# Moving the squared kv products to the Scalar engine and giving GpSimd a third attention term in the first group's blocks 1 to 3

A Trainium2 kernel in raw Bass, reviewed for correctness before it was run.

## The reference

~~~python
import numpy as np
import jax
import jax.numpy as jnp
def _softmax(x, axis=-1):
    return jax.nn.softmax(x, axis=axis)
def _gelu(x):
    return jax.nn.gelu(x, approximate=True)
def _silu(x):
    return jax.nn.silu(x)
def _sigmoid(x):
    return jax.nn.sigmoid(x)
def _layernorm(x, axis=-1, eps=1e-05):
    m = jnp.mean(x, axis=axis, keepdims=True)
    v = jnp.var(x, axis=axis, keepdims=True)
    return (x - m) / jnp.sqrt(v + eps)
def _scatter_add(tgt, idx, src, axis=0):
    return tgt.at[idx].add(src)
def _segment_sum(src, seg, n):
    return jax.ops.segment_sum(src, seg, n)
kernel_name = 'mk_xattn_ffn_d1_seqx_r8_4abb95'
def setup_inputs(seed: int=0):
    np.random.seed(seed)
    _w = jnp.asarray
    def _rec_inputs():
        import jax
        import jax.numpy as jnp
        _rk = jax.random.key(seed)
        x = 0.0003765 + 1 * jax.random.normal(jax.random.fold_in(_rk, 1), (8, 128, 256), jnp.float32)
        _lenS = 128 - jax.random.randint(jax.random.fold_in(_rk, 7), (8,), 0, max(1, 128 // 4) + 1, jnp.int32)
        _lenS2 = 128 - jax.random.randint(jax.random.fold_in(_rk, 8), (8,), 0, max(1, 128 // 4) + 1, jnp.int32)
        _ctx_2048P = jax.random.normal(jax.random.fold_in(_rk, 11), (8, 16, 256), jnp.float32)
        _ctx_2048c = jax.random.dirichlet(jax.random.fold_in(_rk, 511), 0.3 * jnp.ones((16,), jnp.float32), (8, 128))
        _ctx_2048t = jnp.einsum('bsk,bkd->bsd', _ctx_2048c, _ctx_2048P)
        _ctx_2048t = _ctx_2048t * jax.lax.rsqrt(jnp.mean(jnp.square(_ctx_2048t)) + 1e-12) * 0.953939
        ctx_2048 = -0.000292821 + 1.00034 * (_ctx_2048t + 0.3 * jax.random.normal(jax.random.fold_in(_rk, 611), (8, 128, 256), jnp.float32))
        return (x, ctx_2048)
    x, ctx_2048 = _rec_inputs()
    def _L0_xattn_setup():
        import jax, jax.numpy as jnp
        import numpy as np
        key = jax.random.key(seed)
        k1, k2, k3, k4, k5 = jax.random.split(key, 5)
        B, D_MODEL, L = (2, 128, 256)
        HEAD_DIM = 8
        H = D_MODEL // HEAD_DIM
        return {'k': jax.random.normal(k1, (B, D_MODEL, L), dtype=jnp.float32), 'v': jax.random.normal(k2, (B, D_MODEL, L), dtype=jnp.float32), 'q': jax.random.normal(k3, (B, D_MODEL, L), dtype=jnp.float32), 'ssm_kernel': jax.random.normal(k4, (H, L), dtype=jnp.float32), 'D': jax.random.normal(k5, (H,), dtype=jnp.float32), 'head_dim': HEAD_DIM}
    _L0_xattn_all = _L0_xattn_setup()
    _L0_xattn_in = {k: v for k, v in _L0_xattn_all.items() if k in ('ssm_kernel', 'D')}
    del _L0_xattn_all
    def _L0_ffn_setup():
        import jax, jax.numpy as jnp
        import numpy as np
        H, F, E, K = (256, 128, 16, 4)
        ROUTED_SCALE = 1.0
        key = jax.random.key(seed)
        ks = jax.random.split(key, 9)
        s = 0.02
        return {'x': jax.random.normal(ks[0], (4, 64, H), jnp.float32), 'router_w': jax.random.normal(ks[1], (E, H), jnp.float32) * s, 'router_bias': jnp.zeros((E,), jnp.float32), 'expert_gate_w': jax.random.normal(ks[2], (E, F, H), jnp.float32) * s, 'expert_up_w': jax.random.normal(ks[3], (E, F, H), jnp.float32) * s, 'expert_down_w': jax.random.normal(ks[4], (E, H, F), jnp.float32) * s, 'shared_gate_w': jax.random.normal(ks[5], (F, H), jnp.float32) * s, 'shared_up_w': jax.random.normal(ks[6], (F, H), jnp.float32) * s, 'shared_down_w': jax.random.normal(ks[7], (H, F), jnp.float32) * s}
    _L0_ffn_all = _L0_ffn_setup()
    _L0_ffn_in = {k: v for k, v in _L0_ffn_all.items() if k in ('router_w', 'router_bias', 'expert_gate_w', 'expert_up_w', 'expert_down_w', 'shared_gate_w', 'shared_up_w', 'shared_down_w')}
    del _L0_ffn_all
    return {'x': x, 'ctx_2048': ctx_2048, 'L0_xattn_ssm_kernel': _L0_xattn_in['ssm_kernel'], 'L0_xattn_D': _L0_xattn_in['D'], 'L0_ffn_router_w': _L0_ffn_in['router_w'], 'L0_ffn_router_bias': _L0_ffn_in['router_bias'], 'L0_ffn_expert_gate_w': _L0_ffn_in['expert_gate_w'], 'L0_ffn_expert_up_w': _L0_ffn_in['expert_up_w'], 'L0_ffn_expert_down_w': _L0_ffn_in['expert_down_w'], 'L0_ffn_shared_gate_w': _L0_ffn_in['shared_gate_w'], 'L0_ffn_shared_up_w': _L0_ffn_in['shared_up_w'], 'L0_ffn_shared_down_w': _L0_ffn_in['shared_down_w']}
def reference(x, ctx_2048, L0_xattn_ssm_kernel, L0_xattn_D, L0_ffn_router_w, L0_ffn_router_bias, L0_ffn_expert_gate_w, L0_ffn_expert_up_w, L0_ffn_expert_down_w, L0_ffn_shared_gate_w, L0_ffn_shared_up_w, L0_ffn_shared_down_w):
    import jax
    import jax.numpy as jnp
    def _L0_xattn_ref(k, v, q, ssm_kernel, D, head_dim):
        import jax, jax.numpy as jnp
        import numpy as np
        B, HD, L = k.shape
        H = HD // head_dim
        fft_size = 2 * L
        k_ = k.reshape(B, H, head_dim, L)
        v_ = v.reshape(B, H, head_dim, L)
        q_ = q.reshape(B, H, head_dim, L)
        kv = jnp.einsum('bhil,bhjl->bijhl', k_, v_)
        kv_f = jnp.fft.rfft(kv, n=fft_size)
        kernel_f = jnp.fft.rfft(ssm_kernel, n=fft_size)
        y = jnp.fft.irfft(kv_f * kernel_f, n=fft_size)[..., :L]
        out = y + kv * D[None, None, None, :, None]
        out = jnp.einsum('bijhl,bhil->bjhl', out, q_)
        out = jnp.transpose(out, (0, 2, 1, 3)).reshape(B, H * head_dim, L)
        return out.astype(k.dtype)
    def _L0_ffn_ref(x, router_w, router_bias, expert_gate_w, expert_up_w, expert_down_w, shared_gate_w, shared_up_w, shared_down_w):
        import jax, jax.numpy as jnp
        import numpy as np
        H, F, E, K = (256, 128, 16, 4)
        ROUTED_SCALE = 1.0
        orig_shape = x.shape
        h = x.reshape(-1, orig_shape[-1])
        T = h.shape[0]
        logits = h @ router_w.T
        scores = jax.nn.sigmoid(logits)
        choice = scores + router_bias[None, :]
        _, topk_idx = jax.lax.top_k(choice, K)
        topk_w = jnp.take_along_axis(scores, topk_idx, axis=1)
        topk_w = topk_w / (topk_w.sum(-1, keepdims=True) + 1e-20)
        topk_w = topk_w * ROUTED_SCALE
        comb = jnp.zeros((T, E), h.dtype).at[jnp.arange(T)[:, None], topk_idx].set(topk_w)
        g = jnp.einsum('th,efh->tef', h, expert_gate_w)
        u = jnp.einsum('th,efh->tef', h, expert_up_w)
        a = jax.nn.silu(g) * u
        routed = jnp.einsum('tef,te,ehf->th', a, comb, expert_down_w)
        shared = jax.nn.silu(h @ shared_gate_w.T) * (h @ shared_up_w.T) @ shared_down_w.T
        return (routed + shared).reshape(orig_shape)
    x = x + _L0_xattn_ref(ctx_2048, ctx_2048, _layernorm(x, axis=-1), L0_xattn_ssm_kernel, L0_xattn_D, 8)
    x = x + _L0_ffn_ref(_layernorm(x, axis=-1), L0_ffn_router_w, L0_ffn_router_bias, L0_ffn_expert_gate_w, L0_ffn_expert_up_w, L0_ffn_expert_down_w, L0_ffn_shared_gate_w, L0_ffn_shared_up_w, L0_ffn_shared_down_w)
    return x
_drawn_inputs = setup_inputs
def setup_inputs(seed=0):
    import zlib
    import numpy as np
    out = dict(_drawn_inputs(seed))
    spreads = {'L0_ffn_router_bias': (0.0, 0.8)}
    factors = {'L0_ffn_router_w': 8.0,
     'L0_ffn_expert_gate_w': 8.0,
     'L0_ffn_expert_up_w': 8.0,
     'L0_ffn_expert_down_w': 8.0,
     'L0_ffn_shared_gate_w': 8.0,
     'L0_ffn_shared_up_w': 8.0,
     'L0_ffn_shared_down_w': 8.0}
    for name, (base, spread) in spreads.items():
        noise = np.random.default_rng([zlib.crc32(name.encode()), seed]).standard_normal(out[name].shape)
        drawn = base * np.exp(spread * noise) if base else spread * noise
        out[name] = jnp.asarray(drawn.astype(out[name].dtype))
    for name, factor in factors.items():
        out[name] = (out[name] * factor).astype(out[name].dtype)
    return out
~~~

## The kernel before

This version passed the check below.

Parts that the change does not touch are left out, as marked.

~~~python
from contextlib import ExitStack
import concourse.bass as bass
from concourse import mybir
from concourse.alu_op_type import AluOpType as ALU
F32 = mybir.dt.float32
F32R = mybir.dt.float32r
ACT = mybir.ActivationFunctionType
AX_X = mybir.AxisListType.X
P = 128
B = 8
L = 256
CH = L // P
HEADS = 16
HD = 8
PAIRS = HD * (HD + 1) // 2
E = 16
TOPK = 4
F = 128
WE = 6 * P
GU = 4 * P
GROUPS = [4, 4]
NG = len(GROUPS)
NBM = max(GROUPS)
B0 = [sum(GROUPS[:g]) for g in range(NG)]
STEPS = E + 1
HB = 4
BLOCKS = HEADS // HB
POOL_TERMS = 2
WARM_UP = 44
KVJ = 2
KV0 = 4
BC = HB * HD
ROWS = (STEPS - 2) // 3
LOOP_E = 3
AFTER = 2 + LOOP_E * BLOCKS
RING = 3
EPS = 1e-5
SENT = -3.0e38
TAKEN = -1.0e38
SCW = E + TOPK
PAIR_AT = [sum(HD - e for e in range(d)) for d in range(HD)]
def build(nc, kpad, dskip, d_rows, ctx_t, x_nat, x_t, w_all, router_t, bias_rows, out_t):
    with ExitStack() as ctx:
        def sb(name, shape, dt=F32):
            return ctx.enter_context(nc.sbuf_tensor(name, shape, dt))
        def sem(name):
            return ctx.enter_context(nc.semaphore(name))
        krow = sb("krow", [HEADS, P + L])
        drow = sb("drow", [HEADS, 1])
        ctxT = sb("ctxT", [P, B * CH, P])
        xnat = sb("xnat", [P, B, L])
        x1T = sb("x1T", [P, B * CH, P])
        toep = sb("toep", [P, HEADS * L])
        toep_w = sb("toep_w", [P, HB, L])
        W = NBM * CH * PAIRS
        ZW = NBM * CH * BC
        kv = sb("kv", [P, 2, HB, W])
        Y = sb("Y", [P, 2, HB, W])
        Z = sb("Z", [P, 2, HD, ZW])
# ... lines 60 to 64 left out
        NTM = NBM * P
# ... lines 66 to 98 left out
        acc = [ctx.enter_context(nc.psum_tensor(f"acc{c}", [P, 512], F32)) for c in range(CH)]
        G = ctx.enter_context(nc.psum_tensor("G", [P, 512], F32))
        U = ctx.enter_context(nc.psum_tensor("U", [P, 512], F32))
        CB = ctx.enter_context(nc.psum_tensor("CB", [P, 512], F32))
        C = [ctx.enter_context(nc.psum_tensor(f"C{i}", [P, 512], F32)) for i in range(3)]
        cw_dram = nc.dram_tensor("combine_rows", (NG, E, NTM), F32, kind="Internal")
        toep_dram = nc.dram_tensor("toep_rows", (HEADS, P + L), F32, kind="Internal")
        s_k = sem("kernel_rows_loaded")
        s_kd = sem("kernel_rows_with_d")
        s_kout = sem("kernel_rows_stored")
        s_toep0 = sem("toeplitz_block0_loaded")
        s_toep1 = sem("toeplitz_block1_loaded")
        s_toep = sem("toeplitz_rest_loaded")
        s_ddiag = sem("d_diagonals_ready")
        s_tdiag = sem("toeplitz_block0_with_d")
        s_ctx = [sem(f"ctx_loaded{g}") for g in range(NG)]
        s_x = [sem(f"x_loaded{g}") for g in range(NG)]
        s_xT = [sem(f"xT_loaded{g}") for g in range(NG)]
        s_dcol = sem("d_loaded")
        s_router = sem("router_loaded")
        s_bias = sem("bias_loaded")
        s_w = [sem(f"weights_loaded{i}") for i in range(3)]
        s_const = sem("constants_ready")
        s_cstep = sem("constants_step")
        s_cinit = sem("combine_buffers_filled")
        s_chain = sem("vector_chain")
        s_rhi = sem("router_hi")
        s_rlo = sem("router_lo")
        s_var = sem("variances_ready")
        s_rstd = sem("rstd_ready")
        s_nb = sem("norm_bias_ready")
        s_norm = sem("rows_normalised")
        s_qn = sem("query_rows_normalised")
        s_qtp = sem("queries_transposed")
        s_q = sem("queries_ready")
        s_q1 = sem("queries_second_half_ready")
        s_kv0 = sem("kv_block0_vector_part")
        s_kv = sem("kv_ready")
        s_tw = sem("block_toeplitz_ready")
        s_conv = sem("heads_convolved")
        s_y = sem("heads_evacuated")
        s_terms = sem("terms_formed")
        s_pterms = sem("pool_terms_formed")
        s_zp = sem("pool_terms_added")
        s_sum = sem("terms_sum_step")
        s_x1 = sem("attention_added")
        s_xn = sem("x1_transposed")
        s_htp = sem("h_transposed")
        s_hh = sem("h_hi")
        s_hl = sem("h_lo")
        s_lg = sem("logits_ready")
        s_sc = sem("scores_ready")
        s_cx = sem("combine_ready")
        s_ctp = sem("combine_transposed")
        s_comb = sem("combine_in_place")
        s_wgh = sem("gate_up_hi")
        s_wgl = sem("gate_up_lo")
        s_wdh = sem("down_hi")
        s_wdl = sem("down_lo")
        s_sel = sem("select_ready")
        s_spr = sem("combine_spread")
        s_cwt = sem("combine_rows_ready")
        s_cst = sem("combine_rows_stored")
        s_cw = [sem(f"combine_row_on_all_partitions{r}") for r in range(RING)]
        s_g = sem("gate_ready")
        s_u = sem("up_ready")
        s_silu = sem("silu_ready")
        s_t = sem("weighted_silu_ready")
        s_a = sem("act_ready")
        s_ah = sem("act_hi")
# ... lines 169 to 174 left out
        block = ctx.enter_context(nc.Block())
        def gsl(g):
            return slice(B0[g] * CH, (B0[g] + GROUPS[g]) * CH)
        def lncols(i):
            return (4 * i, NBM) if i < 2 else (6 + i, 1) if i < 6 else (12, NBM)
        def wcols(s, first, n):
            return wraw[:, bass.ds(s * WE + first, n)]
        def toeplitz_rows(rows, h0, h1):
            return bass.AP(rows.tensor, rows.offset + h0 * (P + L) + 1, [[1, P], [P + L, h1 - h0], [1, L]])
# ... lines 184 to 195 left out
        def cw_all(r):
            return xnat[:, 2 * r:2 * r + 2, :].rearrange("p b l -> p (b l)")
        x1_first = x1T[:, gsl(0), :].rearrange("p (k c) n -> p k c n", c=CH)
        def result_part(t, g, c):
            return t[:, gsl(g), :].rearrange("p (a c) n -> p c a n", c=CH)[:, c]
        def query_half(g, a):
            return qT[:, gsl(g), :].rearrange("p (a c) n -> p a (c n)", a=2)[:, a, :]
        TERMS = [(d, d, 0, d) for d in range(HD)] + [(d, HD - d, d, 0) for d in range(1, HD)]
        def terms(tt, g, k, buf, first, last):
            y = Y[:, buf].rearrange("p h (c n) -> p h c n", n=PAIRS)
            q = qT[:, gsl(g), bass.ds(k * BC, BC)].rearrange("p c (h i) -> p h c i", i=HD)
            z = Z[:, buf].rearrange("p e (c h j) -> p e h c j", h=HB, j=HD)
            for d, e, qi, zj in TERMS[first:last]:
                ins = tt(z[:, e, :, :, zj:zj + HD - d], y[:, :, :, PAIR_AT[d]:PAIR_AT[d] + HD - d],
                         q[:, :, :, qi:qi + HD - d], ALU.mult)
            return ins
        @block.sync
        def _(sp):
            sp.dma_start(xnat[:, 0:NBM, :], x_nat[0:NBM].rearrange("b p l -> p b l")).then_inc(s_x[0], 16)
            sp.dma_start(ctxT[:, gsl(0), :], ctx_t[:, gsl(0), :]).then_inc(s_ctx[0], 16)
            sp.dma_start(toep_h[:, 0:HB, :], toeplitz_rows(kpad, 0, HB)).then_inc(s_toep0, 16)
            sp.dma_start(xnat[:, NBM:B, :], x_nat[NBM:B].rearrange("b p l -> p b l")).then_inc(s_x[1], 16)
            sp.wait_ge(s_kd, 1)
            sp.dma_start(kdram, krow[:, :]).then_inc(s_kout, 16)
            sp.dma_start(x1T[:, gsl(0), :], x_t[:, gsl(0), :]).then_inc(s_xT[0], 16)
            sp.wait_ge(s_kout, 16)
            sp.dma_start(toep_h[:, HB:2 * HB, :], toeplitz_rows(kdram, HB, 2 * HB)).then_inc(s_toep1, 16)
            sp.dma_start(toep_h[:, 2 * HB:HEADS, :], toeplitz_rows(kdram, 2 * HB, HEADS)).then_inc(s_toep, 16)
            for i, (a, b) in enumerate(((0, 1), (1, 3), (3, STEPS))):
                if i == 2:
                    sp.dma_start(ctxT[:, gsl(1), :], ctx_t[:, gsl(1), :]).then_inc(s_ctx[1], 16)
                sp.dma_start(wraw[:, a * WE:b * WE], w_all[:, a * WE:b * WE]).then_inc(s_w[i], 16)
            sp.dma_start(x1T[:, gsl(1), :], x_t[:, gsl(1), :]).then_inc(s_xT[1], 16)
            def combine_row(g, e, r):
                row = cw_dram.ap()[g, bass.ds(e, 1), :].to_broadcast([P, NTM])
# ... lines 231 to 254 left out
        def _(pool):
            tt = nc.gpsimd.tensor_tensor
            def rsqrt(i):
                pool.wait_ge(s_var, i + 1)
                c, n = lncols(i)
                tt(rstd[:, c:c + n], veps[:, c:c + n], mhalf[:, 0:n], ALU.pow).then_inc(s_rstd, 1)
            def kv_block(g, k, buf, first=0, last=HD):
                x = ctxT[:, gsl(g), bass.ds(k * BC, BC)].rearrange("p c (h i) -> p h c i", i=HD)
                dst = kv[:, buf, :, :].rearrange("p h (c n) -> p h c n", n=PAIRS)
                for d in range(first, last):
                    ins = tt(dst[:, :, :, PAIR_AT[d]:PAIR_AT[d] + HD - d], x[:, :, :, 0:HD - d],
                             x[:, :, :, d:HD], ALU.mult)
                if last == HD:
                    ins.then_inc(s_kv, 1)
            def pool_terms(k):
                pool.wait_ge(s_y, HB * (k + 1))
                if k >= 2:
                    pool.wait_ge(s_x1, k - 1)
                terms(tt, 0, k, k % 2, HD, HD + POOL_TERMS).then_inc(s_pterms, 1)
            def add_half(k):
                pool.wait_ge(s_terms, k + 1)
                z = Z[:, k % 2]
                tt(z[:, 0:2, :], z[:, 0:2, :], z[:, 4:6, :], ALU.add).then_inc(s_zp, 1)
            def gate_up_lo(n, r, s):
                pool.wait_ge(s_wgh, n + 1)
                tt(wlo[:, r, 0:GU], wcols(s, 0, GU), whi[:, r, 0:GU].bitcast(F32), ALU.subtract).then_inc(s_wgl, 1)
            def act_lo(g, n, r):
                pool.wait_ge(s_ah, n + 1)
                nt = GROUPS[g] * P
                tt(alo[:, r, 0:nt], av[:, r, 0:nt], ahi[:, r, 0:nt].bitcast(F32), ALU.subtract).then_inc(s_al, 1)
            nc.gpsimd.memset(mhalf[:, :], -0.5).then_inc(s_cstep, 1)
            nc.gpsimd.memset(ident[:, :], 0.0).then_inc(s_cstep, 1)
            nc.gpsimd.memset(selcol[:, :], 0.0).then_inc(s_cstep, 1)
            nc.gpsimd.memset(flip[:, :], 0.0).then_inc(s_cstep, 1)
            pool.wait_ge(s_cstep, 4)
            nc.gpsimd.affine_select(out=flip[:, :], in_=flip[:, :], compare_op=ALU.not_equal, fill=1.0,
                                    base=1 - P, pattern=[[1, P]], channel_multiplier=1).then_inc(s_const, 1)
            nc.gpsimd.affine_select(out=ident[:, :], in_=ident[:, :], compare_op=ALU.not_equal, fill=1.0,
                                    base=0, pattern=[[-1, P]], channel_multiplier=1).then_inc(s_const, 1)
            nc.gpsimd.affine_select(out=selcol[:, :], in_=selcol[:, :], compare_op=ALU.not_equal, fill=1.0,
                                    base=0, pattern=[[-1, E]], channel_multiplier=1).then_inc(s_cstep, 1)
            pool.wait_ge(s_cstep, 5)
            nc.gpsimd.affine_select(out=selcol[:, :], in_=selcol[:, :], compare_op=ALU.not_equal, fill=1.0,
                                    base=-E, pattern=[[-1, E]], channel_multiplier=1).then_inc(s_const, 1)
            pool.wait_ge(s_ctx[0], 16)
            rsqrt(0)
            kv_block(0, 0, 0, KV0)
            kv_block(0, 1, 1)
            rsqrt(1)
            for k in range(2, BLOCKS):
                pool.wait_ge(s_conv, HB * (k - 1))
                kv_block(0, k, k % 2)
                if k == 2:
                    pool_terms(1)
            add_half(1)
            rsqrt(2)
            pool.wait_ge(s_ctx[1], 16)
            pool.wait_ge(s_conv, HB * 3)
            kv_block(1, 0, 0, last=KVJ)
            pool_terms(2)
            add_half(2)
            rsqrt(3)
            kv_block(1, 0, 0, first=KVJ)
            pool_terms(3)
            gate_up_lo(0, 0, 0)
            add_half(3)
            rsqrt(4)
            rsqrt(5)
            gate_up_lo(1, 1, 1)
            for g in range(NG):
                n0 = g * STEPS
                nxt = g + 1 < NG
                gate_up_lo(n0 + 2, (n0 + 2) % RING, 2)
                act_lo(g, n0, n0 % RING)
                def lo_parts(n, n_at, s):
                    gate_up_lo(n + 2, (n_at + 2) % RING, s + 2)
                    act_lo(g, n, n_at % RING)
                def turn(k, rest, first):
                    for j in range(LOOP_E):
                        n = n0 + 2 + j
                        lo_parts(k * LOOP_E + n, n, k * LOOP_E + (2 + j))
                        if rest and j == 0:
                            kv_block(g + 1, k + 1, 0, first=KVJ)
                        if first and j == 2:
                            pool.wait_ge(s_conv, k * HB + HB * (BLOCKS + 2))
                            kv_block(g + 1, k + 2, 0, last=KVJ)
                lo_parts(n0 + 1, n0 + 1, 1)
                if nxt:
                    pool.wait_ge(s_conv, HB * (BLOCKS + 1))
                    kv_block(g + 1, 1, 0, last=KVJ)
                with pool.Fori(0, BLOCKS - 2) as k:
                    turn(k, nxt, nxt)
                turn(BLOCKS - 2, nxt, False)
                turn(BLOCKS - 1, False, False)
# ... lines 349 to 352 left out
                    if nxt and s == 14:
                        rsqrt(6)
                    if s + 1 < STEPS or nxt:
                        act_lo(g, n, n % RING)
        @block.scalar
        def _(act):
            def normalise(i, dst, src):
                act.wait_ge(s_nb, i + 1)
                c, n = lncols(i)
                for b in range(n):
                    ins = nc.scalar.activation(dst(b), src(b), ACT.Identity, bias=nbias[:, c + b:c + b + 1],
                                               scale=rstd[:, c + b:c + b + 1])
                ins.then_inc(s_norm, 1)
            def query_rows(g):
                act.wait_ge(s_x[g], 16)
                act.wait_ge(s_nb, g + 1)
                if g:
                    act.wait_ge(s_qtp, 2 * g)
                c, n = lncols(g)
                for b in range(n):
                    ins = nc.scalar.activation(hn[:, b, :], xnat[:, B0[g] + b, :], ACT.Identity,
                                               bias=nbias[:, c + b:c + b + 1], scale=rstd[:, c + b:c + b + 1])
                    if b % 2:
                        ins.then_inc(s_qn, 1)
            def queries(g):
                act.wait_ge(s_qtp, 2 * g + 1)
                nc.scalar.copy(query_half(g, 0), acc[0][:, :]).then_inc(s_q, 1)
            def evacuate(g, k, buf, bank, first=0, last=HB):
                for h in range(first, last):
                    act.wait_ge(s_conv, k * HB + (HB * BLOCKS * g + h + 1))
                    nc.scalar.copy(Y[:, buf, h, :], bank(h)[:, 0:W]).then_inc(s_y, 1)
            def gate_up_hi(r, s):
                nc.scalar.copy(whi[:, r, 0:GU], wcols(s, 0, GU)).then_inc(s_wgh, 1)
            def down_hi(r, s):
                nc.scalar.copy(whi[:, r, GU:WE], wcols(s, GU, WE - GU)).then_inc(s_wdh, 1)
            def silu(g, n):
                act.wait_ge(s_g, n + 1)
                nt = GROUPS[g] * P
                nc.scalar.activation(sg[:, 0:nt], G[:, 0:nt], ACT.Silu).then_inc(s_silu, 1)
            def act_hi(g, n, r):
                act.wait_ge(s_a, n + 1)
                nt = GROUPS[g] * P
                nc.scalar.copy(ahi[:, r, 0:nt], av[:, r, 0:nt]).then_inc(s_ah, 1)
            def h_hi_block(k):
                act.wait_ge(s_htp, k + 1)
                nc.scalar.copy(hhi[:, 0, :, k * P:(k + 1) * P],
                               acc[k % 2][:, 0:L].rearrange("p (c n) -> p c n", c=CH)).then_inc(s_hh, 1)
            def scores(g, bank):
                act.wait_ge(s_lg, g + 1)
                nc.scalar.activation(score[:, :, :].rearrange("p b e -> p (b e)"), bank[:, 0:NBM * E],
                                     ACT.Sigmoid).then_inc(s_sc, 1)
            def combine_in_place(g):
                act.wait_ge(s_ctp, g + 1)
                nc.scalar.copy(combT[:, :], C[2][:, :]).then_inc(s_comb, 1)
                if g:
                    act.wait_ge(s_cst, 16 * g)
                nc.scalar.copy(cw_rows, C[2][CW0:CW0 + E, :]).then_inc(s_cwt, 1)
            act.dma_start(dcol[:, :], d_rows).then_inc(s_dcol, 16)
            act.dma_start(krow[:, :], kpad).then_inc(s_k, 16)
            act.dma_start(drow[:, :], dskip).then_inc(s_k, 16)
            act.dma_start(rraw[:, :], router_t).then_inc(s_router, 16)
            act.dma_start(bias[:, :], bias_rows).then_inc(s_bias, 16)
            act.wait_ge(s_const, 1)
            nc.scalar.copy(act_scratch[:, :], mhalf[:, :])
            query_rows(0)
            act.wait_ge(s_router, 16)
            nc.scalar.copy(rhi[:, :], rraw[:, :]).then_inc(s_rhi, 1)
            queries(0)
            evacuate(0, 0, 0, conv_bank)
            query_rows(1)
            evacuate(0, 1, 1, conv_bank)
            queries(1)
            for k in range(BLOCKS):
                if k + 2 < BLOCKS:
                    act.wait_ge(s_terms, k + 1)
                    if k:
                        act.wait_ge(s_pterms, k)
                    evacuate(0, k + 2, k % 2, conv_bank)
                    normalise(2 + k, lambda b: hn[:, 0, :], lambda b, k=k: xn_bank(k)[:, 0:L])
                    h_hi_block(k)
                    if k == 1:
                        act.wait_ge(s_w[0], 16)
                        gate_up_hi(0, 0)
                        act.wait_ge(s_terms, 3)
                        act.wait_ge(s_pterms, 2)
                        evacuate(1, 0, 0, idle_bank)
                        down_hi(0, 0)
                        act.wait_ge(s_w[1], 16)
                        gate_up_hi(1, 1)
                else:
                    normalise(2 + k, lambda b: hn[:, 0, :], lambda b, k=k: xn_bank(k)[:, 0:L])
                    h_hi_block(k)
            scores(0, C[0])
            for g in range(NG):
                n0 = g * STEPS
                nxt = g + 1 < NG
                silu(g, n0)
                gate_up_hi((n0 + 2) % RING, 2)
                down_hi((n0 + 1) % RING, 1)
                act_hi(g, n0, n0 % RING)
                combine_in_place(g)
                if g == 0:
                    act.wait_ge(s_w[2], 16)
                    act.wait_ge(s_toep, 16)
                def turn(k, conv):
                    for j in range(LOOP_E):
                        n = n0 + 2 + j
                        silu(g, k * LOOP_E + n)
                        gate_up_hi((n + 2) % RING, k * LOOP_E + (4 + j))
                        down_hi((n + 1) % RING, k * LOOP_E + (3 + j))
# ... lines 463 to 493 left out
        def _(dve):
# ... lines 495 to 515 left out
            def queries_half(g):
                dve.wait_ge(s_qtp, 2 * g + 2)
                nc.vector.tensor_copy(query_half(g, 1), acc[1][:, :]).then_inc(s_q1, 1)
            def add_to_x(g, k, buf):
                z = Z[:, buf, 0, :].rearrange("p (b c n) -> p b c n", c=CH, n=BC)
                if g == 0:
                    x = x1_first[:, k].rearrange("p c (b n) -> p c b n", n=BC)
                    z = z.rearrange("p b c n -> p c b n")
                else:
                    x = x1T[:, gsl(g), bass.ds(k * BC, BC)].rearrange("p (b c) n -> p b c n", c=CH)
                tt(x, x, z, ALU.add).then_inc(s_x1, 1)
            def first_terms(k):
# ... lines 528 to 532 left out
                else:
                    terms(tt, 0, k, k % 2, 0, HD)
                    ins = terms(tt, 0, k, k % 2, HD + POOL_TERMS, len(TERMS))
                ins.then_inc(s_terms, 1)
            def first_sums(k):
# ... lines 538 to 551 left out
                add_to_x(0, k, k % 2)
            def next_terms(g, k, first, last):
                return terms(tt, g, k, 0, first, last)
            def next_sums(g, k):
                z = Z[:, 0]
# ... lines 557 to 604 left out
                link(tt(chosen[:, 0:n, :], choice[:, 0:n, 0:E], left[:, 0:n, 0:E], ALU.not_equal))
                link(tt(wts[:, 0:n, :], score[:, 0:n, :], chosen[:, 0:n, :], ALU.mult))
                link(nc.vector.tensor_reduce(tot[:, 0:n], wts[:, 0:n, :], AX_X, ALU.add))
                link(nc.vector.tensor_scalar(tot[:, 0:n], tot[:, 0:n], 1e-20, None, ALU.add))
                link(nc.vector.reciprocal(tinv[:, 0:n], tot[:, 0:n]))
                whole = comb[:, 0:n, CW0:CW0 + E].bitcast(F32)
                link(tt(whole, wts[:, 0:n, :], tinv[:, 0:n].unsqueeze(2).to_broadcast([P, n, E]), ALU.mult))
                link(nc.vector.tensor_copy(comb[:, 0:n, 0:E], whole))
                tt(comb[:, 0:n, E:2 * E], whole, comb[:, 0:n, 0:E].bitcast(F32),
                   ALU.subtract).then_inc(s_cx, 1)
            def result(g):
                for c in range(CH):
                    dve.wait_ge(s_acc, CH * g + c + 1)
                    if g == 0:
                        x = x1_first[:, :, c, :]
                        y = acc[c][:, :].rearrange("p (k n) -> p k n", k=BLOCKS)
                    else:
                        x = x1T[:, gsl(g), :].rearrange("p (b c) n -> p c b n", c=CH)[:, c]
                        y = acc[c][:, :].rearrange("p (b n) -> p b n", n=P)
                    tt(x, y, x, ALU.add).then_inc(s_res, 1)
            nc.vector.memset(comb[:, :, :].bitcast(F32), 0.0).then_inc(s_cinit, 1)
            nc.vector.memset(choice[:, :, :], SENT).then_inc(s_cinit, 1)
            dve.wait_ge(s_x[0], 16)
            statistics(0, lambda b: xnat[:, b, :])
            dve.wait_ge(s_dcol, 16)
            dve.wait_ge(s_const, 1)
            tt(d_diag, flip[:, :].unsqueeze(1).to_broadcast([P, HB, P]),
               dcol[:, 0:HB].unsqueeze(2).to_broadcast([P, HB, P]), ALU.mult).then_inc(s_ddiag, 1)
            dve.wait_ge(s_ctx[0], 16)
            x = ctxT[:, gsl(0), 0:BC].rearrange("p c (h i) -> p h c i", i=HD)
            dst = kv[:, 0, :, :].rearrange("p h (c n) -> p h c n", n=PAIRS)
            for d in range(KV0):
                ins = tt(dst[:, :, :, PAIR_AT[d]:PAIR_AT[d] + HD - d], x[:, :, :, 0:HD - d], x[:, :, :, d:HD], ALU.mult)
                if d == 0:
                    dve.wait_ge(s_k, 32)
                    tt(krow[:, P:P + 1], krow[:, P:P + 1], drow[:, :], ALU.add).then_inc(s_kd, 1)
                    norm_bias(0)
            ins.then_inc(s_kv0, 1)
            dve.wait_ge(s_toep0, 16)
            dve.wait_ge(s_ddiag, 1)
            tt(toep_h[:, 0:HB, 0:P], toep_h[:, 0:HB, 0:P], d_diag, ALU.add).then_inc(s_tdiag, 1)
            dve.wait_ge(s_x[1], 16)
            statistics(1, lambda b: xnat[:, NBM + b, :])
            dve.wait_ge(s_rhi, 1)
            tt(rlo[:, :], rraw[:, :], rhi[:, :].bitcast(F32), ALU.subtract).then_inc(s_rlo, 1)
            queries_half(0)
            norm_bias(1)
            dve.wait_ge(s_q1, 1)
            dve.wait_ge(s_q, 1)
            dve.wait_ge(s_xT[0], 16)
            for k in range(BLOCKS + 1):
                if k < BLOCKS:
                    first_terms(k)
                if k >= 1:
                    dve.wait_ge(s_xn, k)
                    statistics(2 + k - 1, lambda b, k=k: xn_bank(k - 1)[:, 0:L])
                if 2 <= k:
                    h_lo_block(k - 2)
                if k == 1:
                    queries_half(1)
                if k < BLOCKS:
                    first_sums(k)
                else:
                    norm_bias(2 + k - 1)
            dve.wait_ge(s_w[0], 16)
# ... lines 670 to 716 left out
                        ins.then_inc(s_hl, 1)
                if nxt:
                    combine(g + 1)
            n = NG * STEPS - 1
            dve.wait_ge(s_ah, n + 1)
            tt(alo[:, n % RING, :], av[:, n % RING, :], ahi[:, n % RING, :].bitcast(F32), ALU.subtract).then_inc(s_al_last, 1)
            result(NG - 1)
        @block.tensor
        def _(pe):
            mm = nc.tensor.matmul
            def keep_busy(n, bank):
                for i in range(n):
                    nc.tensor.transpose(bank[:, 0:P], ident[:, :], ident[:, :])
            def queries(g, a):
                pe.wait_ge(s_qn, 2 * g + a + 1)
                if g:
                    pe.wait_ge((s_q, s_q1)[a], g)
                for b in (2 * a, 2 * a + 1):
                    for c in range(CH):
                        at = (b % 2) * L + c * P
                        ins = nc.tensor.transpose(acc[a][:, at:at + P], hn[:, b, c * P:(c + 1) * P], ident[:, :])
                ins.then_inc(s_qtp, 1)
            def convolve(g, h, buf, out, matrices):
                m = kv[:, buf, h, :].rearrange("p (b c n) -> p b c n", c=CH, n=PAIRS)
                y = out[:, 0:W].rearrange("p (b c n) -> p b c n", c=CH, n=PAIRS)
                near, far = matrices[:, 0:P], matrices[:, P:L]
                mm(y[:, :, 0, :], near, m[:, :, 0, :], start=True, stop=True)
                mm(y[:, :, 1, :], near, m[:, :, 1, :], start=True, stop=False)
                mm(y[:, :, 1, :], far, m[:, :, 0, :], start=False, stop=True).then_inc(s_conv, 1)
            def convolve_first(k, first=0, last=HB):
                pe.wait_ge(s_kv, k + 1)
                for h in range(first, last):
                    if k:
                        pe.wait_ge(s_y, HB * (k - 1) + h + 1)
                    convolve(0, h, k % 2, conv_bank(h), toep_h[:, HB * k + h, :])
            def x1_rows_block(k):
                pe.wait_ge(s_x1, k + 1)
                for c in range(CH):
                    ins = nc.tensor.transpose(xn_bank(k)[:, c * P:(c + 1) * P], x1_first[:, k, c, :], ident[:, :])
                ins.then_inc(s_xn, 1)
            def h_block(k):
                pe.wait_ge(s_norm, k + 1)
                if k == 0:
                    pe.wait_ge(s_q, NG)
                    pe.wait_ge(s_q1, NG)
                if k >= 2:
                    pe.wait_ge(s_hl, k - 1)
                for c in range(CH):
                    ins = nc.tensor.transpose(acc[k % 2][:, c * P:(c + 1) * P], hn[:, 0, c * P:(c + 1) * P],
                                              ident[:, :])
                ins.then_inc(s_htp, 1)
            def product3(out, whi_, wlo_, xhi, xlo, start, stop):
                mm(out, whi_, xhi, start=start, stop=False, skip_group_check=True)
                mm(out, whi_, xlo, start=False, stop=False, skip_group_check=True)
                return mm(out, wlo_, xhi, start=False, stop=stop, skip_group_check=True)
            def router(g, b, bank):
                out = bank[:, b * E:(b + 1) * E]
                for c in range(CH):
                    h1, h2 = (t[:, g % 2, c, b * P:(b + 1) * P] for t in (hhi, hlo))
                    r1, r2 = (t[:, c * E:(c + 1) * E] for t in (rhi, rlo))
                    mm(out, h1, r1, start=(c == 0), stop=False)
                    mm(out, h1, r2, start=False, stop=False)
                    ins = mm(out, h2, r1, start=False, stop=(c == CH - 1))
# ... lines 780 to 801 left out
            def up(g, r):
                hidden(g, r, 1, U).then_inc(s_u, 1)
            def down(g, n, r, first=False, last=False):
                nt = GROUPS[g] * P
                pe.wait_ge(s_ah, n + 1)
                pe.wait_ge(s_wdl, n + 1)
                chunk = [slice(GU + c * P, GU + (c + 1) * P) for c in range(CH)]
                for c in range(CH):
                    mm(acc[c][:, 0:nt], whi[:, r, chunk[c]], ahi[:, r, 0:nt], start=first, stop=False,
                       skip_group_check=True)
                    mm(acc[c][:, 0:nt], wlo[:, r, chunk[c]], ahi[:, r, 0:nt], start=False, stop=False,
                       skip_group_check=True)
                if last and g == NG - 1:
                    pe.wait_ge(s_al_last, 1)
                else:
                    pe.wait_ge(s_al, n + 1)
                for c in range(CH):
                    ins = mm(acc[c][:, 0:nt], whi[:, r, chunk[c]], alo[:, r, 0:nt], start=False, stop=last,
                             skip_group_check=True)
                    if last:
                        ins.then_inc(s_acc, 1)
            pe.wait_ge(s_const, 3)
            keep_busy(WARM_UP, acc[1])
            queries(0, 0)
            pe.wait_ge(s_kv0, 1)
            pe.wait_ge(s_tdiag, 1)
            convolve_first(0, 0, 2)
            queries(0, 1)
            convolve_first(0, 2)
            pe.wait_ge(s_toep1, 16)
            convolve_first(1)
            queries(1, 0)
            queries(1, 1)
            x1_rows_block(0)
            pe.wait_ge(s_toep, 16)
            convolve_first(2)
            x1_rows_block(1)
            h_block(0)
            convolve_first(3)
            h_block(1)
            pe.wait_ge(s_y, HB * BLOCKS)
            x1_rows_block(2)
            pe.wait_ge(s_rlo, 1)
            router(0, 0, C[0])
            pe.wait_ge(s_kv, BLOCKS + 1)
            pe.wait_ge(s_norm, 2)
            for h in range(HB):
                if h >= 2:
                    pe.wait_ge(s_y, HB * BLOCKS + h - 1)
                convolve(1, h, 0, idle_bank(h), toep_h[:, h, :])
            half_a, half_b = slice(0, NTM // 2), slice(NTM // 2, NTM)
            pe.wait_ge(s_wgl, 1)
            pe.wait_ge(s_hl, 2)
            hidden(0, 0, 0, G, half_a)
            pe.wait_ge(s_y, HB * BLOCKS + HB - 1)
            keep_busy(10, CB)
            h_block(2)
            x1_rows_block(3)
            router(0, 1, C[0])
            pe.wait_ge(s_y, HB * BLOCKS + HB)
            hidden(0, 0, 1, U, half_a)
            keep_busy(9, CB)
            h_block(3)
            pe.wait_ge(s_hl, 3)
            router(0, 2, C[0])
            keep_busy(5, CB)
            pe.wait_ge(s_hl, 4)
            router(0, 3, C[0]).then_inc(s_lg, 1)
            hidden(0, 0, 0, G, half_b).then_inc(s_g, 1)
            hidden(0, 0, 1, U, half_b).then_inc(s_u, 1)
            for g in range(NG):
                n0 = g * STEPS
                nxt = g + 1 < NG
                if g:
                    pe.wait_ge(s_silu, n0)
                    gate(g, n0, n0 % RING)
                    pe.wait_ge(s_a, n0)
                    up(g, n0 % RING)
                    down(g - 1, n0 - 1, (n0 - 1) % RING, last=True)
                pe.wait_ge(s_silu, n0 + 1)
                gate(g, n0 + 1, (n0 + 1) % RING)
# ... lines 883 to 886 left out
                if g:
                    pe.wait_ge(s_res, CH * g)
                down(g, n0, n0 % RING, first=True)
                def turn(k, conv):
                    for j in range(LOOP_E):
# ... lines 892 to 905 left out
                for s in range(AFTER, STEPS):
# ... lines 907 to 919 left out
                    if nxt and s == 15:
                        pe.wait_ge(s_norm, BLOCKS + 1)
                        for c, dst in enumerate((C[2], C[0])):
                            for b in range(NBM):
                                ins = nc.tensor.transpose(dst[:, b * P:(b + 1) * P], hn[:, b, c * P:(c + 1) * P],
                                                          ident[:, :])
                        ins.then_inc(s_htp, 1)
                if nxt:
# ... lines 928 to 930 left out
                    ins.then_inc(s_lg, 1)
            down(NG - 1, NG * STEPS - 1, (NG * STEPS - 1) % RING, last=True)
def kernel(x, ctx_2048, L0_xattn_ssm_kernel, L0_xattn_D, L0_ffn_router_w, L0_ffn_router_bias,
           L0_ffn_expert_gate_w, L0_ffn_expert_up_w, L0_ffn_expert_down_w, L0_ffn_shared_gate_w,
# ... lines 935 to 940 left out
    def tokens_first(a):
        a = np.asarray(a)
        first = a[:NBM].reshape(NBM, BLOCKS, BC, CH, P).transpose(4, 1, 3, 0, 2).reshape(P, NBM * CH, P)
        second = a[NBM:].reshape(NBM, P, CH, P).transpose(3, 0, 2, 1).reshape(P, NBM * CH, P)
        return np.ascontiguousarray(np.concatenate([first, second], 1))
    def with_shared(shared, experts):
        return np.concatenate([np.asarray(shared)[None], np.asarray(experts)], 0)
# ... lines 948 to 967 left out
    args = [nc.dram_tensor(name, a.shape, mybir.dt.from_np(a.dtype), kind="ExternalInput").ap()
            for name, a in arrays.items()]
    out = nc.dram_tensor("out_t", (P, B * CH, P), F32, kind="ExternalOutput").ap()
    build(nc, *args, out)
    r = run_bass_kernel_spmd(nc, [arrays], core_ids=[0])
    got = r.results[0]["out_t"]
    first = got[:, :NBM * CH].reshape(P, BLOCKS, CH, NBM, BC).transpose(3, 1, 4, 2, 0).reshape(NBM, P, L)
    second = got[:, NBM * CH:].reshape(P, NBM, CH, P).transpose(1, 3, 2, 0).reshape(NBM, P, L)
    return np.ascontiguousarray(np.concatenate([first, second], 0))
~~~

## The change

The change rebalances the attention phase across engines. The Scalar engine now forms the d = 0 products (the squares) of every first-group kv block and of the second group's block 0, using `ACT.Square` and a new semaphore `s_sq` that the TensorE waits on. GpSimd and VectorE therefore start their pair products at d = 1. GpSimd uses the time it gains to take three instead of two of the wrapped terms of the first group's blocks 1 to 3 from VectorE, through `POOL_TERMS = 3`.

~~~diff
--- before.py
+++ after.py
@@ -24,9 +24,9 @@
 B0 = [sum(GROUPS[:g]) for g in range(NG)]
 STEPS = E + 1
 HB = 4
 BLOCKS = HEADS // HB
-POOL_TERMS = 2
+POOL_TERMS = 3
 WARM_UP = 44
 KVJ = 2
 KV0 = 4
 BC = HB * HD
@@ -133,8 +133,9 @@
         s_q = sem("queries_ready")
         s_q1 = sem("queries_second_half_ready")
         s_kv0 = sem("kv_block0_vector_part")
         s_kv = sem("kv_ready")
+        s_sq = sem("squares_ready")
         s_tw = sem("block_toeplitz_ready")
         s_conv = sem("heads_convolved")
         s_y = sem("heads_evacuated")
         s_terms = sem("terms_formed")
@@ -298,24 +299,24 @@
                                     base=-E, pattern=[[-1, E]], channel_multiplier=1).then_inc(s_const, 1)
             pool.wait_ge(s_ctx[0], 16)
             rsqrt(0)
             kv_block(0, 0, 0, KV0)
-            kv_block(0, 1, 1)
+            kv_block(0, 1, 1, 1)
             rsqrt(1)
             for k in range(2, BLOCKS):
                 pool.wait_ge(s_conv, HB * (k - 1))
-                kv_block(0, k, k % 2)
+                kv_block(0, k, k % 2, 1)
                 if k == 2:
                     pool_terms(1)
             add_half(1)
             rsqrt(2)
             pool.wait_ge(s_ctx[1], 16)
             pool.wait_ge(s_conv, HB * 3)
-            kv_block(1, 0, 0, last=KVJ)
+            kv_block(1, 0, 0, 1, 4)
             pool_terms(2)
             add_half(2)
             rsqrt(3)
-            kv_block(1, 0, 0, first=KVJ)
+            kv_block(1, 0, 0, 4)
             pool_terms(3)
             gate_up_lo(0, 0, 0)
             add_half(3)
             rsqrt(4)
@@ -380,8 +381,12 @@
             def evacuate(g, k, buf, bank, first=0, last=HB):
                 for h in range(first, last):
                     act.wait_ge(s_conv, k * HB + (HB * BLOCKS * g + h + 1))
                     nc.scalar.copy(Y[:, buf, h, :], bank(h)[:, 0:W]).then_inc(s_y, 1)
+            def squares(g, k, buf):
+                x = ctxT[:, gsl(g), k * BC:(k + 1) * BC].rearrange("p c (h i) -> p h c i", i=HD)
+                dst = kv[:, buf, :, :].rearrange("p h (c n) -> p h c n", n=PAIRS)
+                nc.scalar.activation(dst[:, :, :, 0:HD], x, ACT.Square).then_inc(s_sq, 1)
             def gate_up_hi(r, s):
                 nc.scalar.copy(whi[:, r, 0:GU], wcols(s, 0, GU)).then_inc(s_wgh, 1)
             def down_hi(r, s):
                 nc.scalar.copy(whi[:, r, GU:WE], wcols(s, GU, WE - GU)).then_inc(s_wdh, 1)
@@ -413,22 +418,30 @@
             act.dma_start(rraw[:, :], router_t).then_inc(s_router, 16)
             act.dma_start(bias[:, :], bias_rows).then_inc(s_bias, 16)
             act.wait_ge(s_const, 1)
             nc.scalar.copy(act_scratch[:, :], mhalf[:, :])
+            act.wait_ge(s_ctx[0], 16)
+            squares(0, 0, 0)
+            squares(0, 1, 1)
             query_rows(0)
             act.wait_ge(s_router, 16)
             nc.scalar.copy(rhi[:, :], rraw[:, :]).then_inc(s_rhi, 1)
             queries(0)
             evacuate(0, 0, 0, conv_bank)
+            squares(0, 2, 0)
             query_rows(1)
             evacuate(0, 1, 1, conv_bank)
+            squares(0, 3, 1)
             queries(1)
             for k in range(BLOCKS):
                 if k + 2 < BLOCKS:
                     act.wait_ge(s_terms, k + 1)
                     if k:
                         act.wait_ge(s_pterms, k)
                     evacuate(0, k + 2, k % 2, conv_bank)
+                    if k == 0:
+                        act.wait_ge(s_ctx[1], 16)
+                        squares(1, 0, 0)
                     normalise(2 + k, lambda b: hn[:, 0, :], lambda b, k=k: xn_bank(k)[:, 0:L])
                     h_hi_block(k)
                     if k == 1:
                         act.wait_ge(s_w[0], 16)
@@ -632,11 +645,11 @@
                dcol[:, 0:HB].unsqueeze(2).to_broadcast([P, HB, P]), ALU.mult).then_inc(s_ddiag, 1)
             dve.wait_ge(s_ctx[0], 16)
             x = ctxT[:, gsl(0), 0:BC].rearrange("p c (h i) -> p h c i", i=HD)
             dst = kv[:, 0, :, :].rearrange("p h (c n) -> p h c n", n=PAIRS)
-            for d in range(KV0):
+            for d in range(1, KV0):
                 ins = tt(dst[:, :, :, PAIR_AT[d]:PAIR_AT[d] + HD - d], x[:, :, :, 0:HD - d], x[:, :, :, d:HD], ALU.mult)
-                if d == 0:
+                if d == 1:
                     dve.wait_ge(s_k, 32)
                     tt(krow[:, P:P + 1], krow[:, P:P + 1], drow[:, :], ALU.add).then_inc(s_kd, 1)
                     norm_bias(0)
             ins.then_inc(s_kv0, 1)
@@ -744,8 +757,9 @@
                 mm(y[:, :, 1, :], near, m[:, :, 1, :], start=True, stop=False)
                 mm(y[:, :, 1, :], far, m[:, :, 0, :], start=False, stop=True).then_inc(s_conv, 1)
             def convolve_first(k, first=0, last=HB):
                 pe.wait_ge(s_kv, k + 1)
+                pe.wait_ge(s_sq, k + 1)
                 for h in range(first, last):
                     if k:
                         pe.wait_ge(s_y, HB * (k - 1) + h + 1)
                     convolve(0, h, k % 2, conv_bank(h), toep_h[:, HB * k + h, :])
@@ -843,8 +857,9 @@
             x1_rows_block(2)
             pe.wait_ge(s_rlo, 1)
             router(0, 0, C[0])
             pe.wait_ge(s_kv, BLOCKS + 1)
+            pe.wait_ge(s_sq, BLOCKS + 1)
             pe.wait_ge(s_norm, 2)
             for h in range(HB):
                 if h >= 2:
                     pe.wait_ge(s_y, HB * BLOCKS + h - 1)
~~~

## The check

The check is the build for the chip, then a run in the instruction-level simulator with its race detector on. The run must end, and the outputs must be finite and agree with the reference within bounds. The ways it can end:

A. it passes
B. a data race: two accesses to the same memory (SBUF, PSUM or DRAM) that nothing orders, a PSUM bank conflict among them
C. a semaphore race: a wait that different increments can meet, or an increment or clear that is not ordered with a wait and can change what the wait sees
D. deadlock or hang: instructions wait on each other for ever, whether the build finds the cycle, the simulator stops, or the run times out
E. NaN or inf turns up in an output or on the way
F. wrong values: finite, but they differ from the reference by more than the check allows
G. a read of memory that was never written or still holds another tile's data, or an access out of bounds
H. the build refuses the kernel: no space, an operand or instruction that the hardware rules do not allow, or a check of the builder such as low-precision accumulation
I. the chip stops the program with an error

## The review, before the run

**kv coverage.** `squares` fills columns 0:8 of each 36, and `PAIR_AT[1]` is 8, so ScalarE, VectorE and GpSimd write disjoint bytes.
- Block (0,0): ScalarE d=0, VectorE d=1..3, GpSimd d=4..7.
- Blocks (0,1) to (0,3): GpSimd d=1..7.
- Block (1,0): GpSimd d=1..3, then 4..7.
- Later second-group blocks still start at d=0 on GpSimd.

**kv reuse.** Each new ScalarE write into a reused kv buffer follows an evacuation that waited for the old readers.
- `squares(0, 2, 0)` comes after `evacuate(0, 0, ...)`, which waits for `s_conv` 4.
- `squares(0, 3, 1)` comes after `s_conv` 8.
- `squares(1, 0, 0)` comes after `s_conv` 12 and `s_ctx[1]`.

**Counts.** `s_sq` rises five times, on ScalarE only. TensorE waits for 1 to 4 in `convolve_first`, then for `BLOCKS + 1` = 5. `s_kv` still rises once per block, because `kv_block(1, 0, 0, 1, 4)` does not reach `last == HD`. `s_kd` and `norm_bias(0)` move to d == 1, which still runs once.

**Deadlock.** ScalarE now waits for `s_ctx[0]` early and for `s_ctx[1]` after `evacuate(0, 2, ...)`. The sync queue issues both loads without depending on those ScalarE steps. Each square that TensorE needs precedes the ScalarE instruction that needs TensorE's result. No cycle found.

**Shapes.** Source and destination of `squares` are both [P, 4, 8, 8] in fp32. `Square` is an ordinary activation and its result goes to SBUF.

**Y and Z reuse.** The third GpSimd term reads the same Y block. Its reuse is guarded by `s_pterms`, since ScalarE does `act.wait_ge(s_pterms, k)` before overwriting. `pool_terms(k)` waits for `s_x1` before reusing a Z buffer.

**Least trusted place: Z plane 5.** `TERMS[8:11]` are d = 1, 2, 3 with plane e = `HD - d` = 7, 6, 5. With two terms, GpSimd wrote only planes 7 and 6. Now it also writes plane 5, columns j = 0..4.

`add_half` is unchanged: `tt(z[:, 0:2, :], z[:, 0:2, :], z[:, 4:6, :], ALU.add)`. It reads planes 4 and 5, which were formerly all VectorE's output, and its only wait is `pool.wait_ge(s_terms, k + 1)`. That covers VectorE's terms but not GpSimd's own third term.

The term's completion goes to `s_pterms`, which GpSimd never waits on. Nor does `s_terms` imply it. VectorE's shown work in `first_terms(k)` has no use for GpSimd's term of block k. At most the previous block's `first_sums` would have waited for the previous `s_pterms`.

For k = 2 the calls are adjacent: `pool_terms(2)` then `add_half(2)`. For k = 1 and 3 other work lies between, but no wait there depends on the matching `s_pterms`.

This is a read after write on one engine with no semaphore. The kernel guards such cases elsewhere: `pool.wait_ge(s_cstep, 4)` and `5` between GpSimd's memsets and affine selects, `dve.wait_ge(s_ddiag, 1)`, and `dve.wait_ge(s_q1, 1)` for VectorE's own copy. The Trainium skill's GPSIMD Engine Reference says an instruction's completion gates only what waits on its semaphore and does not hold back the next Pool instruction. The stale reads it measured cross cores, whereas here each partition stays with its core. The silicon risk is therefore smaller, but the order is still undeclared.

A race detector that requires observed completion will report plane 5. If it accepts program order within GpSimd, nothing else found here fails: the values are complete and the arithmetic is equivalent. The repair is `pool.wait_ge(s_pterms, k)` in `add_half`.

A 16%, B 76%, C 1%, D 2%, E 1%, F 2%, G 1%, H 1%, I 0%.

Forecast: B

## The result

The version failed with a data race.

~~~text
RaceCondition: Single-core race (core 0)
READ(Z) without proper synchronization with prior op WRITE(Z) which is Pool instruction #36, but this READ is only synchronized with Pool instructions through #26.
Prior Instruction I-218 :  PL TensorTensor out=[dt.float32@Z_set+3328:[[4096, 128], [8, 4], [32, 8], [1, 5]]] in=[dt.float32@Y_set+1173:[[2304, 128], [36, 32], [1, 5]], dt.float32@qT_set+35:[[2048, 128], [8, 4], [128, 8], [1, 5]]] op=AluOpType.mult  update:S[pool_terms_formed]++1
Current Instruction I-228 :  PL TensorTensor wait:S[terms_formed]>=2 out=[dt.float32@Z_set+2048:[[4096, 128], [1, 512]]] in=[dt.float32@Z_set+2048:[[4096, 128], [1, 512]], dt.float32@Z_set+3072:[[4096, 128], [1, 512]]] op=AluOpType.add  update:S[pool_terms_added]++1
~~~

## The repair

A later version passed the same check. Against the failing version:

~~~diff
--- before.py
+++ after.py
@@ -268,18 +268,19 @@
                 if last == HD:
                     ins.then_inc(s_kv, 1)
             def pool_terms(k):
                 pool.wait_ge(s_y, HB * (k + 1))
                 if k >= 2:
                     pool.wait_ge(s_x1, k - 1)
                 terms(tt, 0, k, k % 2, HD, HD + POOL_TERMS).then_inc(s_pterms, 1)
             def add_half(k):
                 pool.wait_ge(s_terms, k + 1)
+                pool.wait_ge(s_pterms, k)
                 z = Z[:, k % 2]
                 tt(z[:, 0:2, :], z[:, 0:2, :], z[:, 4:6, :], ALU.add).then_inc(s_zp, 1)
             def gate_up_lo(n, r, s):
                 pool.wait_ge(s_wgh, n + 1)
                 tt(wlo[:, r, 0:GU], wcols(s, 0, GU), whi[:, r, 0:GU].bitcast(F32), ALU.subtract).then_inc(s_wgl, 1)
             def act_lo(g, n, r):
                 pool.wait_ge(s_ah, n + 1)
                 nt = GROUPS[g] * P
                 tt(alo[:, r, 0:nt], av[:, r, 0:nt], ahi[:, r, 0:nt].bitcast(F32), ALU.subtract).then_inc(s_al, 1)
~~~

## Why

The fault is a GpSimd read after a GpSimd write of `Z` with no wait between them that covers the write. It comes from `POOL_TERMS = 3` together with an `add_half` that was left as it was.

`pool_terms(k)` forms `TERMS[8:8 + POOL_TERMS]`, whose planes are e = 7, 6, 5 for d = 1, 2, 3. With two terms GpSimd wrote planes 7 and 6 only. `add_half` reads `z[:, 4:6, :]`, planes 4 and 5, which were then all VectorE's, and `pool.wait_ge(s_terms, k + 1)` covered them. With three terms the last one writes columns j = 0 to 4 of each group of eight in plane 5, and that wait does not cover it.

The message decodes to exactly this pair. A `Z` buffer is 8 × 256 = 2048 elements, so `Z_set+3328` is 2048 + 5 × 256: buffer 1, plane 5, with an innermost run of 5. `Y_set+1173` is 1152 + 21, buffer 1 at `PAIR_AT[3]`. `qT_set+35` is 32 + 3, so k = 1 and d = 3. The writer is therefore the third term of `pool_terms(1)`, the one that carries `pool_terms_formed`++. The reader adds `Z_set+2048` and `Z_set+3072`, planes 0–1 and 4–5 of buffer 1, and waits for `terms_formed`>=2: it is `add_half(1)`.

In code order `pool_terms(1)` comes first, then `pool.wait_ge(s_conv, HB * (k - 1))` with k = 3, then seven products of `kv_block(0, 3, 1, 1)`, then `add_half(1)`. No wait on that path is downstream of the third term.

The gap between #36 and #26 agrees. Counting engine instructions back from the third term gives two other terms, seven products of `kv_block(0, 2, 0, 1)`, then `rsqrt(1)`: ten back. VectorE reaches `first_terms(1)` after `norm_bias(1)`, so `s_terms` plausibly vouches for `rsqrt(1)`. The body of `norm_bias` is left out, and the code shown does not account for the absolute numbers, so this identification is an inference.

The whole repair is one line in `add_half`: `pool.wait_ge(s_pterms, k)`. In the code shown `pool_terms` is called for k = 1, 2, 3, once each and in that order, so `s_pterms` reaches k when the last term of `pool_terms(k)` completes. The increment sits on the last term, which is the writer of plane 5 itself. GpSimd issues that term before the wait, so no cycle arises. The wait creates a real completion order between the write and the read. It does not merely silence the check.

The rest of the change has nothing to do with the fault: `squares`, `s_sq`, the kv products that start at d = 1, and the moved `s_kd` increment. All of it stands unchanged in the version that passed.

The report names only the pair for k = 1. By the code shown the same unordered pair exists for k = 2 and k = 3, but the message shown names neither. Returning to two terms would also remove the overlap on plane 5 (not run with the other edits).

## On a chip

Not settled by what is shown. The GPSIMD page of the Trainium skill says a Pool instruction does not hold back the next one, and that its write is complete only once drained into SBUF. The stale reads it reports, though, are of partitions another core wrote, while here each core reads only its own partitions, so wrong sums on a chip are neither shown nor ruled out.

## The review in hindsight

The review found the fault and chose the right letter. The deciding step was listing the planes of `TERMS[8:11]` as 7, 6, 5, setting plane 5 against the unchanged `z[:, 4:6, :]`, and asking which semaphore covers it: "That covers VectorE's terms but not GpSimd's own third term." Its suggested repair, `pool.wait_ge(s_pterms, k)` in `add_half`, is the line that the passing version has.

It kept 16% for a pass because it could not tell whether the detector accepts program order within GpSimd. The run answers that it did not for this pair. The kernel's own waits on `s_cstep` between GpSimd instructions, which the review cited, were the best evidence available beforehand.

It put forward k = 2, where the two calls are adjacent. The report was for k = 1, with seven products in between, which the review had also covered: "other work lies between, but no wait there depends on the matching `s_pterms`." Its clearances of `squares`, `s_sq` and the kv coverage are supported by the later pass, since those lines stayed as they were.

## What to carry to other kernels

When a constant moves work from one engine to another, list the exact slices the new owner now writes, then revisit every reader of those slices and ask which semaphore covers the new writer. A reader on the same engine is no exception: the detector here rejected a GpSimd read of a GpSimd write that was ordered by program order alone, with seven other products in between. A wait on the old owner's semaphore does not by itself cover the work that has moved away from it.
